# A change to a kernel

A Trainium2 kernel in raw Bass. Each change is traced through the code before it is run; then its result is given, and at the end why.

## The inputs

The reference program's inputs, by name, type and shape:

~~~text
x: float32 [128, 64, 512]
itok_B_1_198: int32 [128]
L0_cond_weights: float32 [200, 64, 64]
L0_ffn_W1: float32 [2048, 512]
L0_ffn_b1: float32 [2048]
L0_ffn_W2: float32 [512, 2048]
L0_ffn_b2: float32 [512]
~~~

## The kernel

This version passes the check below. Parts that the changes do not touch are left out, as marked.

~~~python
import concourse.bass as bass
from concourse import mybir
from concourse.alu_op_type import AluOpType as ALU
from contextlib import ExitStack
FP32 = mybir.dt.float32
FP16 = mybir.dt.float16
I32 = mybir.dt.int32
I16 = mybir.dt.int16
ACT = mybir.ActivationFunctionType
AX = mybir.AxisListType
RMAX = bass.bass_isa.ReduceOp.max
RADD = bass.bass_isa.ReduceOp.add
P = 128
def build(nc, x, cond, wcond, W1, b1, W2, b2, out):
    B, C, T = x.shape
    S = wcond.shape[0]
    H = W1.shape[0]
    ROWS = B * C
    R = 512
    NB = ROWS // R
    RT = R // P
    KT = T // P
    HT = H // P
    WCH = 4
    HC = HT // WCH
    LOADS = 8
    HL = HT // LOADS
    THRESHOLD, QMAX, EPS = 0.05, 7.0, 1e-8
    TOP = float(2 ** 14)
    TINY = float(2.0 ** -100)
    TINY0 = float(2.0 ** -55)
    EXPONENT = 0x7F800000
    MAGIC = 1.5 * 2 ** 23
    HB = 4
    BB = R // C
    HALF = BB // 2
    MASKED = 2
    COUNTS1 = {0: (0,), 1: (1, 2), 2: (3,)}
    AHEAD, EARLY = 3, 6
    AFTER = {0: [(1, 3)], 1: [(1, 4)], 2: [(1, 5)], 3: [(1, 6), (1, 7)], **{j: [(1, j + 4)] for j in range(4, 12)}}
    for j, more in {8: (0,), 9: (1,), 10: (2, 3), 11: (4,), 12: (5, 6), 13: (7, 8), 14: (9, 10), 15: (11,)}.items():
        AFTER[j] = AFTER.get(j, []) + [(2, n) for n in more]
    TURNED = 12
    ORDER = [(1, j) for j in range(AHEAD)] + [piece for j in range(HT) for piece in AFTER[j]] \
        + [(2, j) for j in range(TURNED, HT)]
    STORES = [1] * 8 + [2] * 6 + [1] * 2
    DIRECT = 2
    x_v = x.rearrange("b c t -> (b c) t").rearrange("(n p) t -> p n t", p=P)
    x_cbt = x.rearrange("b c t -> c b t")
    out_v = out.rearrange("b c t -> (b c) t").rearrange("(n p) t -> p n t", p=P)
# ... lines 51 to 54 left out
    with ctx:
        def sb(name, shape, dt):
            return ctx.enter_context(nc.sbuf_tensor(name, shape, dt))
        def pb(name, shape, dt):
            return ctx.enter_context(nc.psum_tensor(name, shape, dt))
        def sem(name):
            return ctx.enter_context(nc.semaphore(name))
        NY = NB - 2
        y = sb("y", [P, NY, RT, T], FP32)
        yx = sb("yx", [P, RT, T], FP32)
# ... lines 65 to 84 left out
        b1t = sb("b1t", [P, HT], FP32)
        st = sb("st", [P, 128], FP32)
        ymax = sb("ymax", [P, NB * RT], FP32)
        ALL = slice(0, 2)
        CUT = {0: [(slice(m, m + 1), slice(n, n + 1)) for m in (0, 1) for n in (0, 1)],
# ... lines 90 to 92 left out
        PIECES = [(b, m, n) for b in range(NB) for m, n in CUT.get(b, [(ALL, ALL)])]
        LAST_OF = {b: i for i, (b, _, _) in enumerate(PIECES)}
        BY_VECTOR = (0, 1, 3)
        def y_of(b):
            return y[:, b, :, :] if b < NY else (yx[:, :, :], psEnd[1])[b - NY]
        def y_piece(b, m, n):
            return (y_of(b) if b < NY else psEnd[b - NY]).rearrange("p (m n) t -> p m n t", m=2)[:, m, n, :]
        def q_piece(b, m, n):
            return y_piece(b, m, n).bitcast(I16).rearrange("p m n (t w) -> p m n t w", w=2)[:, :, :, :, 0]
        def x_piece(b, m, n):
            return xhalf[b][m.start] if b in xhalf else xtail[b][:, m, n, :]
# ... lines 104 to 106 left out
        def f16(ap):
            return ap.bitcast(FP16).rearrange("p s r t -> p (s r t)")
        w1abs = y[:, 0:4, :, :].rearrange("p s r t -> p (s r) t")
        w1s = y[:, 4:8, :, :].rearrange("p s r t -> p (s r) t")
        w2s = y[:, 8:12, :, :].rearrange("p s r t -> p (s r t)").rearrange("p (n h) -> p n h", n=RT)
        pos1 = f16(y[:, 12:14, :, :]).rearrange("p (j t) -> p j t", j=HT)
        mask1 = hsp[:, 0, :, :]
# ... lines 114 to 118 left out
        wdirect = ws[:, :, :, :].rearrange("p a b d -> p (a b d)").bitcast(FP32)\
            .rearrange("p (b r d) -> p b r d", b=DIRECT, d=C)
        ones_f, ramp, idf, wide_x = (yx[:, r, 0:P] for r in range(RT))
        wide_w, wide1, turned32 = (yx[:, r, P:2 * P] for r in range(3))
        cf = g[:, :, :]
        def place(ap):
            return ap.rearrange("p (m n t) -> p m n t", m=2, n=2)
# ... lines 126 to 137 left out
        APART = (6, 8, 9, 10, 11)
        XS = len(xtail)
# ... lines 140 to 142 left out
        def stat(n=1):
            s = [next(slots) for _ in range(n)]
            return st[:, s[0]:s[0] + n]
        wm1, wm2 = stat(LOADS), stat(RT)
        base, pcol, upper, pc64 = stat(), stat(), stat(), stat()
        m1, m1r, mxw0, mxw0r, bxw0, pxw0 = stat(), stat(), stat(2), stat(2), stat(2), stat(2)
        mx1, mx1r = stat(2), stat(2)
        mx2, mx2r = stat(), stat()
        dl1, nd1, dl2, nd2 = stat(), stat(), stat(), stat()
        rs1, rs1s, rs1r = stat(WCH), stat(), stat()
        n1, n1c, sm1, alpha1, alpha1p = stat(), stat(), stat(), stat(), stat()
# ... lines 154 to 157 left out
        n2, n2c, alpha2 = stat(), stat(), stat()
        pm, ms, mr = stat(KT), stat(2), stat(2)
        bc, pc, rc, s_c = stat(), stat(), stat(), stat()
        bh, bh2, ph, rh, s_h = stat(), stat(), stat(), stat(), stat()
        ascale, yscale = stat(), stat()
        ym, ymr, qs, qi = stat(), stat(), stat(), stat()
        magp, zero, first_gelu = stat(), stat(), stat()
        ps = pb("ps", [P, HB + 4, T], FP32)
        psH = ps[:, 0:HB, :]
        psC = ps[:, HB:HB + 2, :].rearrange("p i (k r) -> p (i k) r", k=KT // 2)
        psY = ps[:, HB + 2:, :]
        psCd = ps[:, HB:HB + 2, :].rearrange("p s (k r) -> p s k r", k=KT)
        psCd0 = psH[:, 0:2, :].rearrange("p s (k r) -> p s k r", k=KT)
        psN = ps[:, HB, :]
        psM = psY[:, 1, :].rearrange("p (q m) -> p q m", m=P)
        def direct(b, s):
            return [(xdirect[b][s * C:(s + 1) * C, 2 * h:2 * h + 2, :], x_cbt[:, bass.ds(b * BB + 4 * h + 2 * s, 2), :])
                    for h in range(2)]
        def rows_of_side(ap, half, s):
            first_row = (half * HALF + 2 * s) * C
            return ap[:, :, first_row:first_row + 2 * C]
        psEnd = [ps[:, 0:HB, :], ps[:, HB:, :]]
        cond_loaded, b1_loaded, b2_loaded = sem("cond_loaded"), sem("b1_loaded"), sem("b2_loaded")
        w1_loaded = [sem(f"w1_loaded{c}") for c in range(LOADS)]
        w2_loaded = [sem(f"w2_loaded{c}") for c in range(RT)]
        w_gathered = [sem("w_gathered0"), sem("w_gathered1")]
        pool_waited = sem("pool_waited")
        consts_made, idx_made, ids_made = sem("consts_made"), sem("idx_made"), sem("ids_made")
        b1_turned, zero_made = sem("b1_turned"), sem("zero_made")
        b1_ready, b1max_part, b1max_all = sem("b1_ready"), sem("b1max_part"), sem("b1max_all")
        wide_made, wide_turned = sem("wide_made"), sem("wide_turned")
        wd_gathered = [sem(f"wd_gathered{b}") for b in range(DIRECT)]
        c0_hi_made, c0_split = sem("c0_hi_made"), sem("c0_split")
        w1abs_made = sem("w1abs_made")
        relu_summed = sem("relu_summed")
        max2_part, max2_all = sem("max2_part"), sem("max2_all")
        sum1_part, sum1_all = sem("sum1_part"), sem("sum1_all")
        sum2_part, sum2_all = sem("sum2_part"), sem("sum2_all")
        delta1_ready = sem("delta1_ready")
        t1_made, t2_made = sem("t1_made"), sem("t2_made")
        w_turned, w_stored = sem("w_turned"), sem("w_stored")
        n1_counted, n2_counted = sem("n1_counted"), sem("n2_counted")
        n_read, n2_read = sem("n_read"), sem("n2_read")
        xd_loaded, xdirect_loaded = sem("xd_loaded"), sem("xdirect_loaded")
        xw_part, xw_all, xscale_ready = sem("xw_part"), sem("xw_all"), sem("xscale_ready")
        xhi_made, x_split = sem("xhi_made"), sem("x_split")
# ... lines 204 to 217 left out
        o_stored = sem("o_stored")
        block = ctx.enter_context(nc.Block())
        @block.sync
        def _(sp):
            def load_direct(b, sides):
                for s in sides:
                    for to, rows in direct(b, s):
                        sp.dma_start(to, rows).then_inc(xdirect_loaded, 16)
            def load_half(n, first_batch):
                for a in range(2):
                    sp.dma_start(xd[a * C:(a + 1) * C, :, :], x_cbt[:, bass.ds(first_batch, HALF), :])\
                        .then_inc(xd_loaded, 16)
            load_direct(0, (0,))
            for c in range(LOADS):
                sp.dma_start(w1s[:, c * HL:(c + 1) * HL, :], W1_v[:, c * HL:(c + 1) * HL, :]).then_inc(w1_loaded[c], 16)
            for n in range(RT):
                sp.dma_start(w2s[:, n, :], W2_v[:, n, :]).then_inc(w2_loaded[n], 16)
            sp.wait_ge(delta1_ready, 1)
            load_half(0, DIRECT * BB)
            sp.wait_ge(t1_made, HT // MASKED)
            sp.wait_ge(w1abs_made, LOADS)
            load_direct(1, (0, 1))
            with sp.Fori(1, 2 * (NB - DIRECT)) as n:
                sp.wait_ge(x_split, n)
                load_half(n, n * HALF + DIRECT * BB)
            def transfers(b, m, n):
                cut = [slice(i, i + 1) for i in range(m.start, m.stop)] if b in APART else [m]
                return [(slice(b * RT + 2 * c.start + n.start, b * RT + 2 * (c.stop - 1) + n.stop), x_piece(b, c, n), n) for c in cut]
            def rows_of(view, rows, n):
                return view[:, rows, :].rearrange("p (m n) t -> p m n t", n=n.stop - n.start)
            def load_tail(b):
                for rows, to, n in transfers(b, ALL, ALL):
                    sp.dma_start(to, rows_of(x_v, rows, n)).then_inc(xt_loaded[b], 16)
            def load_half_tail(b, h):
                m = slice(h, h + 1)
                sp.dma_start(x_piece(b, m, ALL), rows_of(x_v, slice(b * RT + 2 * h, b * RT + 2 * h + 2), ALL))\
                    .then_inc(xt_half_loaded[b][h], 16)
            sp.wait_ge(c_made, 2 * NB)
            load_tail(0)
            sp.wait_ge(h_summed, NB * HT - HT // 2)
            load_tail(1)
            sp.wait_ge(h_summed, NB * HT)
            for b in range(2, 4):
                load_tail(b)
            sp.wait_ge(y_moved, 1)
            sp.wait_ge(y_maxed, (NB - 1) * RT)
            load_tail(4)
            sp.wait_ge(h_split, NB * HT)
            load_tail(5)
            sp.wait_ge(quarters_used, 1)
            load_tail(6)
            sp.wait_ge(quarters_used, 2)
            load_tail(7)
            load_tail(8)
            sp.wait_ge(quarters_used, 3)
            load_tail(9)
            load_half_tail(10, 0)
            sp.wait_ge(eighth_used, 1)
            load_half_tail(10, 1)
            sp.wait_ge(y_summed, NB * RT)
            load_half_tail(11, 0)
            load_half_tail(11, 1)
            stores = 0
            for i, (b, m, n) in enumerate(PIECES):
                sp.wait_ge(o_made, i + 1)
                for rows, source, cols in transfers(b, m, n):
                    sp.dma_start(rows_of(out_v, rows, cols), source).then_inc(o_stored, 16)
                    stores += 1
                if i == LAST_OF[b] and b < NB - XS:
                    load_tail(b + XS)
            sp.wait_ge(o_stored, 16 * stores)
        @block.gpsimd
        def _(pool):
            def gather(b, columns):
                nc.gpsimd.tensor_copy(ids[:, :], columns).then_inc(ids_made, 1)
                pool.wait_ge(ids_made, b - DIRECT + 1)
                pool.sem_inc(pool_waited, 1)
                for j in range(BB):
                    nc.gpsimd.indirect_dma_start(
                        out=wg[:, j, :], out_offset=None, in_=w_rows[:, :],
                        in_offset=bass.IndirectOffsetOnAxis(ap=ids[:, j:j + 1], axis=0)).then_inc(w_gathered[j // HALF], 16)
            def gather_direct(b):
                for r in range(RT):
                    nc.gpsimd.indirect_dma_start(
                        out=wdirect[:, b, r, :], out_offset=None, in_=w_rows[:, :],
                        in_offset=bass.IndirectOffsetOnAxis(ap=idsd[:, b, r:r + 1], axis=0)).then_inc(wd_gathered[b], 16)
            pool.wait_ge(idx_made, 1)
            gather_direct(0)
            def all_max(part, count, out_ap, in_ap, all_sem):
                pool.wait_ge(part, count)
                pool.sem_inc(pool_waited, 1)
                nc.gpsimd.partition_all_reduce(out_ap, in_ap, P, RMAX).then_inc(all_sem, 1)
            def all_max_c(b):
                all_max(cmax_part, b, mr, ms, cmax_all)
            all_max(b1max_part, 1, mx1r[:, 1:2], mx1[:, 1:2], b1max_all)
            gather_direct(1)
            pool.wait_ge(sum1_part, 1)
            nc.gpsimd.partition_all_reduce(rs1r, rs1s, P, RADD).then_inc(sum1_all, 1)
            all_max(max2_part, 1, mx2r, mx2, max2_all)
            pool.wait_ge(sum2_part, 1)
            nc.gpsimd.partition_all_reduce(sum2r, sum2, P, RADD).then_inc(sum2_all, 1)
            def block_step(i, columns):
                all_max_c(i + 1)
                gather(i + 2, columns)
                for h in range(2):
                    all_max(xw_part, 2 * i + 1 + h, xwr, xw, xw_all)
            block_step(0, idx[:, 2 * BB:3 * BB])
            with pool.Fori(1, NB - 2) as i:
                pool.wait_ge(x_split, 2 * i)
                block_step(i, idx[:, bass.ds((i + 2) * BB, BB)])
            all_max_c(NB - 1)
            pool.wait_ge(ymax_part, 1)
            nc.gpsimd.partition_all_reduce(ymr, ym, P, RMAX).then_inc(ymax_all, 1)
        @block.tensor
        def _(pe):
            def condition(b, half):
                pe.wait_ge(x_split, 2 * (b - DIRECT) + half + 1)
                pe.wait_ge(c_copied, 2 * (b - 1) + half)
                for k in range(KT):
                    tk = slice(k * P, (k + 1) * P)
                    for j in range(HALF):
                        n = half * HALF + j
                        for a in range(2):
                            last = nc.tensor.matmul(psC[:, k, j * C:(j + 1) * C], xs[:, n, tk], ws[:, a, n, :],
                                                    start=(a == 0), stop=(a == 1))
                last.then_inc(c_made, 1)
            def condition_direct(b, half, bank):
                for k in range(KT):
                    for j in range(2):
                        for s in range(2):
                            side = slice(s * C, (s + 1) * C)
                            last = nc.tensor.matmul(bank[:, s, k, j * C:(j + 1) * C],
                                                    xdirect[b][side, 2 * half + j, k * P:(k + 1) * P],
                                                    wdirect[side, b, 2 * half + j, :], start=True, stop=True)
                last.then_inc(c_made, 1)
            def all_partitions(q, wide):
                nc.tensor.transpose(psM[:, q, :], wide, idf).then_inc(wide_turned, 1)
            def first(b, j, wait_bank=True, wait_c=True):
                if wait_bank:
                    pe.wait_ge(g_made, HT * b + j - HB + 1)
                for k in range(KT):
                    if wait_c and j == 0 and k % (KT // 2) == 0:
                        pe.wait_ge(c_split, 2 * (b - 1) + k // (KT // 2) + 1)
                    for a in range(2):
                        last = nc.tensor.matmul(psH[:, j % HB, :], T1T[:, k, j * P:(j + 1) * P], csp[:, a, k, :],
                                                start=(k == 0 and a == 0), stop=(k == KT - 1 and a == 1))
                last.then_inc(h_summed, 1)
            def second(b, r, wait_bank=True):
                if wait_bank:
                    pe.wait_ge(y_stored, RT * b + r - 1)
                for j in range(HT):
                    if r == 0:
                        pe.wait_ge(h_split, HT * b + j + 1)
                    for a in range(2):
                        last = nc.tensor.matmul(psY[:, r % 2, :], hsp[:, a, j, r * P:(r + 1) * P], T2T[:, j, :],
                                                start=(j == 0 and a == 0), stop=(j == HT - 1 and a == 1))
                last.then_inc(y_summed, 1)
            def count1(c):
                pe.wait_ge(t1_made, (c + 1) * HC // MASKED)
                for j in range(c * HC, (c + 1) * HC):
                    last = nc.tensor.matmul(psN, ones[:, :], mask1[:, j, :], start=(j == 0), stop=(j == HT - 1))
                if c == WCH - 1:
                    last.then_inc(n1_counted, 1)
            def count2():
                pe.wait_ge(t2_made, WCH)
                for n in range(RT):
                    for c in range(WCH):
                        hc = slice(c * T, (c + 1) * T)
                        nc.tensor.matmul(psN, ones[:, :], tern2[:, n, hc], start=(n == 0 and c == 0), stop=False)
                        last = nc.tensor.matmul(psN, twos[:, :], neg2[:, n, hc], start=False,
                                                stop=(n == RT - 1 and c == WCH - 1))
                last.then_inc(n2_counted, 1)
            def turn(n, pieces):
                if n >= 2:
                    pe.wait_ge(w_stored, n - 1)
                for q, piece in enumerate(pieces):
                    for m, (part, factor) in enumerate(piece):
                        last = nc.tensor.matmul(psY[:, n % 2, q * P:(q + 1) * P], part, factor[:, :],
                                                start=(m == 0), stop=(m == len(piece) - 1))
                last.then_inc(w_turned, 1)
            def turn1(j):
                pe.wait_ge(t1_made, j // MASKED + 1)
                tk = [slice(k * P, (k + 1) * P) for k in range(KT)]
                turn(ORDER.index((1, j)), [((pos1[:, j, t], ident2), (mask1[:, j, t], nident)) for t in tk])
            def turn2(j):
                pe.wait_ge(t2_made, j // HC + 1)
                turn(ORDER.index((2, j)), [((tern2[:, n, j * P:(j + 1) * P], ident),) for n in range(RT)])
            pe.wait_ge(consts_made, 1)
            pe.wait_ge(b1_loaded, 16)
            nc.tensor.transpose(psY[:, 0, 0:HT], b1r[:, :], idf[0:HT, 0:HT]).then_inc(b1_turned, 1)
            pe.wait_ge(wide_made, 1)
            all_partitions(0, wide_x)
            pe.wait_ge(wide_made, 2)
            all_partitions(1, wide_w)
            pe.wait_ge(xdirect_loaded, 64)
            pe.wait_ge(wd_gathered[0], 16 * RT)
            condition_direct(0, 0, psCd)
            condition_direct(0, 1, psCd0)
            pe.wait_ge(wide_made, 3)
            all_partitions(2, wide1)
            pe.wait_ge(b1_ready, 1)
            for j in range(AHEAD):
                turn1(j)
            pe.wait_ge(c0_split, 4)
            for j in range(HT):
                pe.wait_ge(w_stored, ORDER.index((1, j)) + 1)
                first(0, j, wait_bank=j >= HB, wait_c=False)
                for c in COUNTS1.get(j, ()):
                    count1(c)
                for weight, n in AFTER[j]:
                    turn1(n) if weight == 1 else turn2(n)
            for j in range(TURNED, HT):
                turn2(j)
            pe.wait_ge(n_read, 1)
            count2()
            pe.wait_ge(w_stored, 2 * HT)
            def block_step(i, first_block):
                if not first_block:
                    condition(i + 1, 0)
                second(i, 0, wait_bank=not first_block)
                if first_block:
                    pe.wait_ge(xdirect_loaded, 128)
                    pe.wait_ge(wd_gathered[1], 16 * RT)
                    pe.wait_ge(n2_read, 1)
                    condition_direct(1, 0, psCd)
                else:
                    condition(i + 1, 1)
                second(i, 1, wait_bank=not first_block)
                if first_block:
                    pe.wait_ge(c_copied, 1)
                    condition_direct(1, 1, psCd)
                for r in range(2, RT):
                    second(i, r)
# ... lines 451 to 453 left out
            with pe.Fori(1, NB - 1) as i:
                block_step(i, False)
            def last_second(r, j, last):
                for a in range(2):
                    ins = nc.tensor.matmul(psEnd[1][:, r, :], hsp[:, a, j, r * P:(r + 1) * P], T2T[:, j, :],
                                           start=(j == 0 and a == 0), stop=(last and a == 1))
                return ins
# ... lines 461 to 468 left out
            LATE = HT - 2
            def finish(r, from_j):
                for j in range(from_j, HT):
                    if r == 0:
                        pe.wait_ge(h_split, HT * (NB - 1) + j + 1)
                    ins = last_second(r, j, j == HT - 1)
                ins.then_inc(y_summed, 1)
            finish(0, 3 * HT // 4)
            finish(1, 3 * HT // 4)
            for r in (2, 3):
                for j in range(3 * HT // 4, LATE):
                    ins = last_second(r, j, False)
            ins.then_inc(eighth_used, 1)
            finish(2, LATE)
            finish(3, LATE)
        @block.scalar
        def _(act):
            act.dma_start(condb[:, :], cond.rearrange("(a b) -> a b", a=1).to_broadcast([P, B])).then_inc(cond_loaded, 16)
            for to, rows in direct(0, 1):
                act.dma_start(to, rows).then_inc(xdirect_loaded, 16)
            act.dma_start(b1r[:, :], b1.rearrange("(j p) -> j p", p=P)).then_inc(b1_loaded, 16)
            def copy_c(b, half):
                act.wait_ge(c_made, 2 * b + half + 1)
                rows = slice(half * HALF * C, (half + 1) * HALF * C)
                nc.scalar.activation(cf[:, :, rows], psC[:, :, :], ACT.Copy, scale=cinv[:, half:half + 1]).then_inc(c_copied, 1)
            def copy_c_direct(b, half):
                act.wait_ge(c_made, 2 * b + half + 1)
                nc.scalar.activation(rows_of_side(cf, half, 0), psCd[:, 0, :, :], ACT.Copy)
                nc.scalar.activation(rows_of_side(cf, half, 1), psCd[:, 1, :, :], ACT.Copy).then_inc(c_copied, 1)
            def high_c0(half, bank):
                act.wait_ge(cscale_ready, 1)
                act.wait_ge(c_made, half + 1)
                for s in range(2):
                    nc.scalar.activation(rows_of_side(csp[:, 0, :, :], half, s), bank[:, s, :, :], ACT.Copy, scale=s_c)\
                        .then_inc(c0_hi_made, 1)
            def high_x(n, half):
                act.wait_ge(xscale_ready, n + 1)
                js = slice(half * HALF, (half + 1) * HALF)
                nc.scalar.activation(xs[:, js, :], xd, ACT.Copy, scale=sxw[:, 0:1])
                nc.scalar.activation(ws[:, 0, js, :], wg[:, js, :], ACT.Copy, scale=sxw[:, 1:2]).then_inc(xhi_made, 1)
            def high_c(b):
                act.wait_ge(cscale_ready, b + 1)
                act.wait_ge(c_copied, 2 * b)
                for k in (slice(0, KT // 2), slice(KT // 2, KT)):
                    nc.scalar.activation(csp[:, 0, k, :], cf[:, k, :], ACT.Copy, scale=s_c).then_inc(chi_made, 1)
            def gelu(b, j, wait_slot=True):
                act.wait_ge(h_summed, HT * b + j + 1)
                if wait_slot:
                    act.wait_ge(h_split, HT * b + j - HB + 1)
                nc.scalar.activation(g[:, j % HB, :], psH[:, j % HB, :], ACT.Gelu, bias=b1t[:, j:j + 1],
                                     scale=ascale).then_inc(g_made, 1)
            def high_h(b, j):
                act.wait_ge(g_made, HT * b + j + 1)
                nc.scalar.activation(hsp[:, 0, j, :], g[:, j % HB, :], ACT.Copy, scale=s_h).then_inc(hhi_made, 1)
            def hidden(b, beside, wait_c=True):
                act.wait_ge(hscale_ready, b + 1)
                if wait_c:
                    act.wait_ge(c_split, 2 * b)
                for j in range(HT):
                    gelu(b, j, wait_slot=j >= HB)
                    if j:
                        high_h(b, j - 1)
                    beside(j)
                high_h(b, HT - 1)
            def store(n):
                weight, j = ORDER[n]
                act.wait_ge(w_turned, n + 1)
                if weight == 1:
                    nc.scalar.activation(T1T[:, :, j * P:(j + 1) * P],
                                         psY[:, n % 2, :].rearrange("p (k h) -> p k h", k=KT), ACT.Copy).then_inc(w_stored, 1)
                else:
                    nc.scalar.activation(T2T[:, j, :], psY[:, n % 2, :], ACT.Copy).then_inc(w_stored, 1)
            act.wait_ge(zero_made, 1)
            nc.scalar.activation(first_gelu, zero, ACT.Gelu)
            def absolute(c):
                act.wait_ge(w1_loaded[c], 16)
                nc.scalar.activation(w1abs[:, c * HL:(c + 1) * HL, :], w1s[:, c * HL:(c + 1) * HL, :], ACT.Abs)\
                    .then_inc(w1abs_made, 1)
            for c in range(5):
                absolute(c)
            high_c0(0, psCd)
            absolute(5)
            absolute(6)
            high_c0(1, psCd0)
            absolute(7)
            act.dma_start(b2b[:, :], b2.rearrange("(a n) -> a n", a=1).to_broadcast([P, T])).then_inc(b2_loaded, 16)
            act.wait_ge(delta1_ready, 1)
            act.wait_ge(w1abs_made, LOADS)
            def relu1(c):
                dump = T2T[:, c * HC:(c + 1) * HC, :]
                nc.scalar.activation(dump, w1abs[:, c * HC:(c + 1) * HC, :], ACT.Relu, bias=nd1,
                                     accum_out=rs1[:, c:c + 1]).then_inc(relu_summed, 1)
            relu1(0)
            store(0)
            store(1)
            relu1(1)
            store(2)
            relu1(2)
            store(3)
            relu1(3)
            act.wait_ge(relu_summed, WCH)
            for n in range(4, EARLY):
                store(n)
            def stores(j):
                done = EARLY + sum(STORES[:j])
                for n in range(done, done + STORES[j]):
                    store(n)
            hidden(0, stores, wait_c=False)
            for n in range(EARLY + sum(STORES), 2 * HT):
                store(n)
            act.wait_ge(h_split, HT)
            copy_c_direct(1, 0)
            def block_step(i, first_block=False, last=False):
                if not first_block:
                    act.wait_ge(h_split, HT * i + HT)
                    copy_c(i + 1, 0)
                copy_c_direct(1, 1) if first_block else copy_c(i + 1, 1)
                high_c(i + 1)
                if not last:
                    high_x(2 * i, 0)
                hidden(i + 1, lambda j: high_x(2 * i + 1, 1) if j == 5 and not last else None)
            block_step(0, first_block=True)
            with act.Fori(1, NB - 2) as i:
                block_step(i)
            block_step(NB - 2, last=True)
            act.wait_ge(y_stored, RT * (NB - 1))
            nc.scalar.activation(psEnd[0], yx[:, :, :], ACT.Copy).then_inc(y_moved, 1)
            act.wait_ge(q_ready, 1)
            act.wait_ge(y_moved, 1)
            for i, piece in enumerate(PIECES):
                if i not in BY_VECTOR:
                    nc.scalar.activation(y_piece(*piece), y_piece(*piece), ACT.Identity, scale=qi, bias=magp).then_inc(q_rounded, 1)
        @block.vector
        def _(dve):
            steps = [0]
            def link(ins):
                steps[0] += 1
                ins.then_inc(dve_step, 1)
                dve.wait_ge(dve_step, steps[0])
            def bits(ap):
                return ap.bitcast(I32)
            def max_c(b, lk):
                dve.wait_ge(c_copied, 2 * b)
                lk(nc.vector.tensor_reduce(pm, cf, AX.X, ALU.max, apply_absolute_value=True))
                nc.vector.tensor_reduce(ms[:, 0:1], pm, AX.X, ALU.max)
                nc.vector.tensor_reduce(ms[:, 1:2], pm, AX.X, ALU.add).then_inc(cmax_part, 1)
            def scale_c(b, lk):
                dve.wait_ge(cmax_all, b)
                lk(nc.vector.tensor_scalar(bc, mr[:, 0:1], TINY, None, ALU.max))
                lk(nc.vector.tensor_scalar(bits(pc), bits(bc), EXPONENT, None, ALU.bitwise_and))
                lk(nc.vector.reciprocal(rc, pc))
                nc.vector.tensor_scalar(s_c, rc, TOP, None, ALU.mult).then_inc(cscale_ready, 1)
            def scale_h(b, lk):
                lk(nc.vector.tensor_scalar(bh, mr[:, 1:2], alpha1p, mx1r[:, 1:2], ALU.mult, ALU.add))
                lk(nc.vector.tensor_scalar(bh2, bh, TINY, None, ALU.max))
                lk(nc.vector.tensor_scalar(bits(ph), bits(bh2), EXPONENT, None, ALU.bitwise_and))
                lk(nc.vector.reciprocal(rh, ph))
                nc.vector.tensor_scalar(s_h, rh, TOP, None, ALU.mult)
                nc.vector.tensor_scalar(ascale, pc, 1.0 / TOP, alpha1, ALU.mult, ALU.mult).then_inc(hscale_ready, 1)
            def low_c(b):
                dve.wait_ge(cscale_ready, b + 1)
                for h in range(2):
                    dve.wait_ge(chi_made, 2 * (b - 1) + h + 1)
                    k = slice(h * KT // 2, (h + 1) * KT // 2)
                    nc.vector.scalar_tensor_tensor(out=csp[:, 1, k, :].rearrange("p k r -> p (k r)"),
                                                   in0=cf[:, k, :].rearrange("p k r -> p (k r)"), scalar=s_c,
                                                   in1=csp[:, 0, k, :].rearrange("p k r -> p (k r)"),
                                                   op0=ALU.mult, op1=ALU.subtract).then_inc(c_split, 1)
            def low_h(b, j):
                dve.wait_ge(hhi_made, HT * b + j + 1)
                nc.vector.scalar_tensor_tensor(out=hsp[:, 1, j, :], in0=g[:, j % HB, :], scalar=s_h,
                                               in1=hsp[:, 0, j, :], op0=ALU.mult, op1=ALU.subtract).then_inc(h_split, 1)
            def store_y(b, r, tile_y, bank=None):
                dve.wait_ge(y_summed, RT * b + r + 1)
                nc.vector.scalar_tensor_tensor(out=tile_y, in0=psY[:, r % 2, :] if bank is None else bank, scalar=yscale, in1=b2b[:, :],
                                               op0=ALU.mult, op1=ALU.add).then_inc(y_stored, 1)
            def max_y(b, r, tile_y, slot, wait_last=True):
                dve.wait_ge(y_stored, RT * b + r + 1)
                if wait_last:
                    dve.wait_ge(y_maxed, RT * b + r)
                nc.vector.tensor_reduce(slot, tile_y, AX.X, ALU.max, apply_absolute_value=True).then_inc(y_maxed, 1)
            def ternary2(c):
                hc = slice(c * HC * P, (c + 1) * HC * P)
                link(nc.vector.tensor_scalar(neg2[:, :, hc], w2s[:, :, hc], nd2, None, ALU.is_lt))
                nc.vector.scalar_tensor_tensor(out=tern2[:, :, hc], in0=w2s[:, :, hc], scalar=dl2, in1=neg2[:, :, hc],
                                               op0=ALU.is_gt, op1=ALU.subtract).then_inc(t2_made, 1)
            def low_c0(half, s, bank):
                dve.wait_ge(c0_hi_made, 2 * half + s + 1)
                nc.vector.scalar_tensor_tensor(out=rows_of_side(csp[:, 1, :, :], half, s), in0=bank[:, s, :, :], scalar=s_c,
                                               in1=rows_of_side(csp[:, 0, :, :], half, s),
                                               op0=ALU.mult, op1=ALU.subtract).then_inc(c0_split, 1)
            def max_xw(n, half, b):
                dve.wait_ge(xd_loaded, 32 * n + 32)
                dve.wait_ge(w_gathered[half], 16 * HALF * (b - DIRECT) + 16 * HALF)
                js = slice(half * HALF, (half + 1) * HALF)
                nc.vector.tensor_reduce(xw[:, 0:1], xd, AX.XY, ALU.max, apply_absolute_value=True)
                nc.vector.tensor_reduce(xw[:, 1:2], wg[:, js, :], AX.XY, ALU.max, apply_absolute_value=True)\
                    .then_inc(xw_part, 1)
            def scale_xw(n, half, lk):
                dve.wait_ge(xw_all, n + 1)
                lk(nc.vector.tensor_scalar(bxw, xwr, TINY, None, ALU.max))
                lk(nc.vector.tensor_scalar(bits(pxw), bits(bxw), EXPONENT, None, ALU.bitwise_and))
                lk(nc.vector.reciprocal(rxw, pxw))
                nc.vector.tensor_scalar(sxw, rxw, TOP, None, ALU.mult).then_inc(xscale_ready, 1)
                lk(nc.vector.tensor_scalar(cinv[:, half:half + 1], pxw[:, 0:1], 1.0 / TOP, None, ALU.mult))
                lk(nc.vector.tensor_scalar(cinv[:, half:half + 1], cinv[:, half:half + 1], 1.0 / TOP, pxw[:, 1:2],
                                           ALU.mult, ALU.mult))
            def low_x(n, half):
                dve.wait_ge(xhi_made, n + 1)
                dve.wait_ge(xscale_ready, n + 1)
                js = slice(half * HALF, (half + 1) * HALF)
                def flat(ap):
                    return ap.rearrange("p b t -> p (b t)")
                low = flat(xs[C:P, js, :])
                nc.vector.scalar_tensor_tensor(out=low, in0=flat(xd[C:P, :, :]), scalar=sxw[C:P, 0:1], in1=low,
                                               op0=ALU.mult, op1=ALU.subtract)
                nc.vector.scalar_tensor_tensor(out=flat(ws[:, 1, js, :]), in0=flat(wg[:, js, :]), scalar=sxw[:, 1:2],
                                               in1=flat(ws[:, 0, js, :]), op0=ALU.mult, op1=ALU.subtract)\
                    .then_inc(x_split, 1)
# ... lines 688 to 700 left out
            link(nc.vector.tensor_tensor(idt, idt, condb[:, :], ALU.add))
            link(nc.vector.tensor_scalar(idt, idt, 0.0, float(S - 1), ALU.max, ALU.min))
            link(nc.vector.tensor_scalar(idx[:, :], idt, float(C), pc64, ALU.mult, ALU.add))
            by_side = idx[:, 0:DIRECT * BB].rearrange("p (g s j) -> p s g j", s=2, j=2)
            for s in range(2):
                side = slice(s * C, (s + 1) * C)
                last = nc.vector.tensor_copy(idsd[side, :, :].rearrange("p b (h j) -> p (b h) j", j=2), by_side[side, s, :, :])
            last.then_inc(idx_made, 1)
            nc.vector.tensor_scalar(idf, ramp, pcol, None, ALU.is_equal)
            nc.vector.memset(ones[:, :], 1.0)
            nc.vector.memset(twos[:, :], 2.0)
            nc.vector.tensor_scalar(ident[:, :], ramp, pcol, None, ALU.is_equal)
            nc.vector.tensor_scalar(ident2[:, :], ramp, pcol, 2.0, ALU.is_equal, ALU.mult)
            nc.vector.tensor_scalar(nident[:, :], ramp, pcol, -1.0, ALU.is_equal, ALU.mult).then_inc(consts_made, 1)
            def wide(to, column):
                nc.vector.tensor_scalar(to, ones_f, column, None, ALU.mult).then_inc(wide_made, 1)
            def max_w1(c):
                dve.wait_ge(w1_loaded[c], 16)
                return nc.vector.tensor_reduce(wm1[:, c:c + 1], w1s[:, c * HL:(c + 1) * HL, :], AX.XY, ALU.max,
                                               apply_absolute_value=True)
            dve.wait_ge(xdirect_loaded, 64)
            link(nc.vector.tensor_reduce(mxw0[:, 0:1], xdirect[0], AX.XY, ALU.max, apply_absolute_value=True))
            wide(wide_x, mxw0[:, 0:1])
            max_w1(0)
            dve.wait_ge(b1_turned, 1)
            nc.vector.tensor_copy(b1t[:, :], psY[:, 0, 0:HT]).then_inc(b1_ready, 1)
            dve.wait_ge(b1_ready, 1)
            nc.vector.tensor_reduce(mx1[:, 1:2], b1t[:, :], AX.X, ALU.max, apply_absolute_value=True).then_inc(b1max_part, 1)
            max_w1(1)
            dve.wait_ge(wd_gathered[0], 16 * RT)
            link(nc.vector.tensor_reduce(mxw0[:, 1:2], wdirect[:, 0, :, :], AX.XY, ALU.max, apply_absolute_value=True))
            wide(wide_w, mxw0[:, 1:2])
            max_w1(2)
            dve.wait_ge(wide_turned, 2)
            link(nc.vector.tensor_reduce(mxw0r, psM[:, 0:2, :], AX.X, ALU.max))
            link(nc.vector.tensor_scalar(bxw0, mxw0r, TINY0, None, ALU.max))
            link(nc.vector.tensor_scalar(bits(pxw0), bits(bxw0), EXPONENT, None, ALU.bitwise_and))
            link(nc.vector.tensor_scalar(pc, pxw0[:, 0:1], float(2 * C), pxw0[:, 1:2], ALU.mult, ALU.mult))
            link(nc.vector.reciprocal(rc, pc))
            nc.vector.tensor_scalar(s_c, rc, TOP, None, ALU.mult).then_inc(cscale_ready, 1)
            nc.vector.tensor_scalar(mr[:, 1:2], pc, float(2 * KT), None, ALU.mult)
            for c in range(3, LOADS):
                last = max_w1(c)
            link(last)
            link(nc.vector.tensor_reduce(m1, wm1, AX.X, ALU.max))
            wide(wide1, m1)
            dve.wait_ge(cscale_ready, 1)
            low_c0(0, 0, psCd)
            dve.wait_ge(wide_turned, 3)
            link(nc.vector.tensor_reduce(m1r, psM[:, 2, :], AX.X, ALU.max))
            nc.vector.tensor_scalar(dl1, m1r, THRESHOLD, None, ALU.mult)
            link(nc.vector.tensor_scalar(nd1, m1r, -THRESHOLD, None, ALU.mult))
            dve.sem_inc(delta1_ready, 1)
            def flat1(w, c):
                return w[:, c * MASKED:(c + 1) * MASKED, :].rearrange("p j t -> p (j t)")
            def masks1(c):
                nc.vector.tensor_scalar(flat1(mask1, c), flat1(w1abs, c), dl1, None, ALU.is_gt)
                nc.vector.tensor_scalar(flat1(pos1, c), flat1(w1s, c), dl1, None, ALU.is_gt).then_inc(t1_made, 1)
            dve.wait_ge(w1abs_made, LOADS)
            masks1(0)
            low_c0(0, 1, psCd)
            low_c0(1, 0, psCd0)
            low_c0(1, 1, psCd0)
            for c in range(1, HT // MASKED):
                masks1(c)
            def max_w2(n):
                dve.wait_ge(w2_loaded[n], 16)
                return nc.vector.tensor_reduce(wm2[:, n:n + 1], w2s[:, n, :], AX.X, ALU.max,
                                               apply_absolute_value=True)
            dve.wait_ge(relu_summed, WCH)
            nc.vector.tensor_reduce(rs1s, rs1, AX.X, ALU.add).then_inc(sum1_part, 1)
            dve.wait_ge(n1_counted, 1)
            nc.vector.tensor_reduce(n1, psN, AX.X, ALU.add).then_inc(n_read, 1)
            dve.wait_ge(n_read, 1)
            link(nc.vector.tensor_scalar(n1c, n1, 1.0, None, ALU.max))
            link(nc.vector.reciprocal(n1c, n1c))
            dve.wait_ge(sum1_all, 1)
            link(nc.vector.scalar_tensor_tensor(out=sm1, in0=n1, scalar=dl1, in1=rs1r, op0=ALU.mult, op1=ALU.add))
            link(nc.vector.tensor_scalar(alpha1, sm1, n1c, None, ALU.mult))
            link(nc.vector.tensor_scalar(alpha1p, alpha1, float(P), None, ALU.mult))
# ... lines 781 to 783 left out
            for n in range(RT):
                last = max_w2(n)
                if n >= 2:
                    low_h(0, n - 2)
            link(last)
            nc.vector.tensor_reduce(mx2, wm2, AX.X, ALU.max).then_inc(max2_part, 1)
            low_h(0, 2)
            dve.wait_ge(max2_all, 1)
# ... lines 792 to 799 left out
            for n in range(RT):
                link(nc.vector.scalar_tensor_tensor(out=dump_v, in0=w2s[:, n, :], scalar=1.0, in1=tern2[:, n, :],
                                                    op0=ALU.mult, op1=ALU.mult, accum_out=aw2[:, n:n + 1]))
                if n == 0:
                    dve.wait_ge(n2_counted, 1)
                    nc.vector.tensor_reduce(n2, psN, AX.X, ALU.add).then_inc(n2_read, 1)
            nc.vector.tensor_reduce(sum2, aw2, AX.X, ALU.add).then_inc(sum2_part, 1)
            dve.wait_ge(n2_read, 1)
            link(nc.vector.tensor_scalar(n2c, n2, 1.0, None, ALU.max))
# ... lines 809 to 842 left out
            def tiles_of(b):
                return lambda r: y_of(b)[:, r, :], lambda r: ymax[:, RT * b + r:RT * b + r + 1]
            block_step(0, *tiles_of(0), link, True)
            STEPS = 19
# ... lines 847 to 849 left out
                def lk(ins):
                    done[0] += 1
                    ins.then_inc(dve_step, 1)
                    dve.wait_ge(dve_step, STEPS * i + (start + done[0]))
# ... lines 854 to 862 left out
            dve.wait_ge(y_maxed, RT * NB)
            nc.vector.tensor_reduce(ym, ymax[:, :], AX.X, ALU.max).then_inc(ymax_part, 1)
            dve.wait_ge(ymax_all, 1)
            link(nc.vector.tensor_scalar(qs, ymr, 1.0 / QMAX, EPS, ALU.mult, ALU.add))
            nc.vector.reciprocal(qi, qs).then_inc(q_ready, 1)
            def rounded(i):
                nc.vector.tensor_scalar(y_piece(*PIECES[i]), y_piece(*PIECES[i]), qi, MAGIC, ALU.mult, ALU.add)\
                    .then_inc(q_rounded_vector, 1)
            def added(i):
                b = PIECES[i][0]
                if i in BY_VECTOR:
                    dve.wait_ge(q_rounded_vector, BY_VECTOR.index(i) + 1)
                else:
                    dve.wait_ge(q_rounded, i + 1 - sum(v < i for v in BY_VECTOR))
                if b in xhalf:
                    dve.wait_ge(xt_half_loaded[b][PIECES[i][1].start], 16)
                else:
                    dve.wait_ge(xt_loaded[b], 32 if b in APART else 16)
                nc.vector.scalar_tensor_tensor(out=x_piece(*PIECES[i]), in0=q_piece(*PIECES[i]), scalar=qs, in1=x_piece(*PIECES[i]),
                                               op0=ALU.mult, op1=ALU.add).then_inc(o_made, 1)
# ... lines 883 to 889 left out
_INS = ['x', 'itok_B_1_198', 'L0_cond_weights', 'L0_ffn_W1', 'L0_ffn_b1', 'L0_ffn_W2', 'L0_ffn_b2']
def kernel(**inputs):
# ... lines 892 to 898 left out
    for name in _INS:
        a = _np.ascontiguousarray(inputs[name])
        arrays[f"in_{name}"] = a
        args.append(nc.dram_tensor(f"in_{name}", a.shape, _mybir.dt.from_np(a.dtype), kind="ExternalInput").ap())
    out = nc.dram_tensor("out_0", arrays["in_x"].shape, FP32, kind="ExternalOutput").ap()
# ... lines 904 to 907 left out
~~~

## The check

Each version is built for the chip and then run in the instruction-level simulator with its race detector on. The run must end, and the outputs must be finite and agree with the reference within bounds. A version can fail by a data race, a semaphore race, a deadlock, NaN or inf, wrong values, a read of memory that it has not written, or a refusal by the build. The simulator fills memory that was never written with NaN and refuses most reads of bytes that still belong to an earlier tile.

## Change 1, to the kernel above

~~~diff
--- before.py
+++ after.py
@@ -35,7 +35,6 @@
     BB = R // C
     HALF = BB // 2
     MASKED = 2
-    COUNTS1 = {0: (0,), 1: (1, 2), 2: (3,)}
     AHEAD, EARLY = 3, 6
     AFTER = {0: [(1, 3)], 1: [(1, 4)], 2: [(1, 5)], 3: [(1, 6), (1, 7)], **{j: [(1, j + 4)] for j in range(4, 12)}}
     for j, more in {8: (0,), 9: (1,), 10: (2, 3), 11: (4,), 12: (5, 6), 13: (7, 8), 14: (9, 10), 15: (11,)}.items():
@@ -168,6 +167,7 @@
         psY = ps[:, HB + 2:, :]
         psCd = ps[:, HB:HB + 2, :].rearrange("p s (k r) -> p s k r", k=KT)
         psCd0 = psH[:, 0:2, :].rearrange("p s (k r) -> p s k r", k=KT)
+        psCd1 = psH[:, 2:4, :].rearrange("p s (k r) -> p s k r", k=KT)
         psN = ps[:, HB, :]
         psM = psY[:, 1, :].rearrange("p (q m) -> p q m", m=P)
         def direct(b, s):
@@ -185,7 +185,8 @@
         consts_made, idx_made, ids_made = sem("consts_made"), sem("idx_made"), sem("ids_made")
         b1_turned, zero_made = sem("b1_turned"), sem("zero_made")
         b1_ready, b1max_part, b1max_all = sem("b1_ready"), sem("b1max_part"), sem("b1max_all")
-        wide_made, wide_turned = sem("wide_made"), sem("wide_turned")
+        wide_made, wide_turned, wide_used = sem("wide_made"), sem("wide_turned"), sem("wide_used")
+        mask1_made = sem("mask1_made")
         wd_gathered = [sem(f"wd_gathered{b}") for b in range(DIRECT)]
         c0_hi_made, c0_split = sem("c0_hi_made"), sem("c0_split")
         w1abs_made = sem("w1abs_made")
@@ -227,12 +228,12 @@
                 for a in range(2):
                     sp.dma_start(xd[a * C:(a + 1) * C, :, :], x_cbt[:, bass.ds(first_batch, HALF), :])\
                         .then_inc(xd_loaded, 16)
-            load_direct(0, (0,))
             for c in range(LOADS):
                 sp.dma_start(w1s[:, c * HL:(c + 1) * HL, :], W1_v[:, c * HL:(c + 1) * HL, :]).then_inc(w1_loaded[c], 16)
+            load_direct(0, (0, 1))
             for n in range(RT):
                 sp.dma_start(w2s[:, n, :], W2_v[:, n, :]).then_inc(w2_loaded[n], 16)
-            sp.wait_ge(delta1_ready, 1)
+            sp.wait_ge(wide_used, 1)
             load_half(0, DIRECT * BB)
             sp.wait_ge(t1_made, HT // MASKED)
             sp.wait_ge(w1abs_made, LOADS)
@@ -373,7 +374,7 @@
                                                 start=(j == 0 and a == 0), stop=(j == HT - 1 and a == 1))
                 last.then_inc(y_summed, 1)
             def count1(c):
-                pe.wait_ge(t1_made, (c + 1) * HC // MASKED)
+                pe.wait_ge(mask1_made, c + 1)
                 for j in range(c * HC, (c + 1) * HC):
                     last = nc.tensor.matmul(psN, ones[:, :], mask1[:, j, :], start=(j == 0), stop=(j == HT - 1))
                 if c == WCH - 1:
@@ -406,24 +407,27 @@
             pe.wait_ge(b1_loaded, 16)
             nc.tensor.transpose(psY[:, 0, 0:HT], b1r[:, :], idf[0:HT, 0:HT]).then_inc(b1_turned, 1)
             pe.wait_ge(wide_made, 1)
-            all_partitions(0, wide_x)
+            all_partitions(2, wide1)
+            pe.wait_ge(b1_ready, 1)
+            count1(0)
+            count1(1)
             pe.wait_ge(wide_made, 2)
             all_partitions(1, wide_w)
+            pe.wait_ge(wide_made, 3)
+            all_partitions(0, wide_x)
             pe.wait_ge(xdirect_loaded, 64)
             pe.wait_ge(wd_gathered[0], 16 * RT)
-            condition_direct(0, 0, psCd)
-            condition_direct(0, 1, psCd0)
-            pe.wait_ge(wide_made, 3)
-            all_partitions(2, wide1)
-            pe.wait_ge(b1_ready, 1)
+            condition_direct(0, 0, psCd0)
+            condition_direct(0, 1, psCd1)
+            count1(2)
+            count1(3)
+            pe.wait_ge(wide_used, 1)
             for j in range(AHEAD):
                 turn1(j)
             pe.wait_ge(c0_split, 4)
             for j in range(HT):
                 pe.wait_ge(w_stored, ORDER.index((1, j)) + 1)
                 first(0, j, wait_bank=j >= HB, wait_c=False)
-                for c in COUNTS1.get(j, ()):
-                    count1(c)
                 for weight, n in AFTER[j]:
                     turn1(n) if weight == 1 else turn2(n)
             for j in range(TURNED, HT):
@@ -484,8 +488,6 @@
         @block.scalar
         def _(act):
             act.dma_start(condb[:, :], cond.rearrange("(a b) -> a b", a=1).to_broadcast([P, B])).then_inc(cond_loaded, 16)
-            for to, rows in direct(0, 1):
-                act.dma_start(to, rows).then_inc(xdirect_loaded, 16)
             act.dma_start(b1r[:, :], b1.rearrange("(j p) -> j p", p=P)).then_inc(b1_loaded, 16)
             def copy_c(b, half):
                 act.wait_ge(c_made, 2 * b + half + 1)
@@ -544,13 +546,8 @@
                 act.wait_ge(w1_loaded[c], 16)
                 nc.scalar.activation(w1abs[:, c * HL:(c + 1) * HL, :], w1s[:, c * HL:(c + 1) * HL, :], ACT.Abs)\
                     .then_inc(w1abs_made, 1)
-            for c in range(5):
+            for c in range(LOADS):
                 absolute(c)
-            high_c0(0, psCd)
-            absolute(5)
-            absolute(6)
-            high_c0(1, psCd0)
-            absolute(7)
             act.dma_start(b2b[:, :], b2.rearrange("(a n) -> a n", a=1).to_broadcast([P, T])).then_inc(b2_loaded, 16)
             act.wait_ge(delta1_ready, 1)
             act.wait_ge(w1abs_made, LOADS)
@@ -559,13 +556,13 @@
                 nc.scalar.activation(dump, w1abs[:, c * HC:(c + 1) * HC, :], ACT.Relu, bias=nd1,
                                      accum_out=rs1[:, c:c + 1]).then_inc(relu_summed, 1)
             relu1(0)
-            store(0)
-            store(1)
             relu1(1)
-            store(2)
             relu1(2)
-            store(3)
+            high_c0(0, psCd0)
             relu1(3)
+            high_c0(1, psCd1)
+            for n in range(4):
+                store(n)
             act.wait_ge(relu_summed, WCH)
             for n in range(4, EARLY):
                 store(n)
@@ -718,51 +715,58 @@
                 dve.wait_ge(w1_loaded[c], 16)
                 return nc.vector.tensor_reduce(wm1[:, c:c + 1], w1s[:, c * HL:(c + 1) * HL, :], AX.XY, ALU.max,
                                                apply_absolute_value=True)
+            for c in range(LOADS):
+                last = max_w1(c)
+                if c == 0:
+                    dve.wait_ge(b1_turned, 1)
+                    nc.vector.tensor_copy(b1t[:, :], psY[:, 0, 0:HT]).then_inc(b1_ready, 1)
+                    dve.wait_ge(b1_ready, 1)
+                    nc.vector.tensor_reduce(mx1[:, 1:2], b1t[:, :], AX.X, ALU.max, apply_absolute_value=True)\
+                        .then_inc(b1max_part, 1)
+            link(last)
+            link(nc.vector.tensor_reduce(m1, wm1, AX.X, ALU.max))
+            wide(wide1, m1)
+            dve.wait_ge(wd_gathered[0], 16 * RT)
+            link(nc.vector.tensor_reduce(mxw0[:, 1:2], wdirect[:, 0, :, :], AX.XY, ALU.max, apply_absolute_value=True))
+            wide(wide_w, mxw0[:, 1:2])
+            dve.wait_ge(wide_turned, 1)
+            link(nc.vector.tensor_reduce(m1r, psM[:, 2, :], AX.X, ALU.max))
+            nc.vector.tensor_scalar(dl1, m1r, THRESHOLD, None, ALU.mult)
+            link(nc.vector.tensor_scalar(nd1, m1r, -THRESHOLD, None, ALU.mult))
+            dve.sem_inc(delta1_ready, 1)
+            def flat1(w, c, size):
+                return w[:, c * size:(c + 1) * size, :].rearrange("p j t -> p (j t)")
+            def mask_w1(c):
+                nc.vector.tensor_scalar(flat1(mask1, c, HC), flat1(w1abs, c, HC), dl1, None, ALU.is_gt).then_inc(mask1_made, 1)
+            def positive_w1(c):
+                nc.vector.tensor_scalar(flat1(pos1, c, MASKED), flat1(w1s, c, MASKED), dl1, None, ALU.is_gt).then_inc(t1_made, 1)
+            dve.wait_ge(w1abs_made, LOADS)
+            mask_w1(0)
+            mask_w1(1)
             dve.wait_ge(xdirect_loaded, 64)
             link(nc.vector.tensor_reduce(mxw0[:, 0:1], xdirect[0], AX.XY, ALU.max, apply_absolute_value=True))
             wide(wide_x, mxw0[:, 0:1])
-            max_w1(0)
-            dve.wait_ge(b1_turned, 1)
-            nc.vector.tensor_copy(b1t[:, :], psY[:, 0, 0:HT]).then_inc(b1_ready, 1)
-            dve.wait_ge(b1_ready, 1)
-            nc.vector.tensor_reduce(mx1[:, 1:2], b1t[:, :], AX.X, ALU.max, apply_absolute_value=True).then_inc(b1max_part, 1)
-            max_w1(1)
-            dve.wait_ge(wd_gathered[0], 16 * RT)
-            link(nc.vector.tensor_reduce(mxw0[:, 1:2], wdirect[:, 0, :, :], AX.XY, ALU.max, apply_absolute_value=True))
-            wide(wide_w, mxw0[:, 1:2])
-            max_w1(2)
-            dve.wait_ge(wide_turned, 2)
+            mask_w1(2)
+            dve.wait_ge(wide_turned, 3)
             link(nc.vector.tensor_reduce(mxw0r, psM[:, 0:2, :], AX.X, ALU.max))
+            dve.sem_inc(wide_used, 1)
             link(nc.vector.tensor_scalar(bxw0, mxw0r, TINY0, None, ALU.max))
             link(nc.vector.tensor_scalar(bits(pxw0), bits(bxw0), EXPONENT, None, ALU.bitwise_and))
             link(nc.vector.tensor_scalar(pc, pxw0[:, 0:1], float(2 * C), pxw0[:, 1:2], ALU.mult, ALU.mult))
             link(nc.vector.reciprocal(rc, pc))
             nc.vector.tensor_scalar(s_c, rc, TOP, None, ALU.mult).then_inc(cscale_ready, 1)
             nc.vector.tensor_scalar(mr[:, 1:2], pc, float(2 * KT), None, ALU.mult)
-            for c in range(3, LOADS):
-                last = max_w1(c)
-            link(last)
-            link(nc.vector.tensor_reduce(m1, wm1, AX.X, ALU.max))
-            wide(wide1, m1)
+            mask_w1(3)
+            for c in range(4):
+                positive_w1(c)
             dve.wait_ge(cscale_ready, 1)
-            low_c0(0, 0, psCd)
-            dve.wait_ge(wide_turned, 3)
-            link(nc.vector.tensor_reduce(m1r, psM[:, 2, :], AX.X, ALU.max))
-            nc.vector.tensor_scalar(dl1, m1r, THRESHOLD, None, ALU.mult)
-            link(nc.vector.tensor_scalar(nd1, m1r, -THRESHOLD, None, ALU.mult))
-            dve.sem_inc(delta1_ready, 1)
-            def flat1(w, c):
-                return w[:, c * MASKED:(c + 1) * MASKED, :].rearrange("p j t -> p (j t)")
-            def masks1(c):
-                nc.vector.tensor_scalar(flat1(mask1, c), flat1(w1abs, c), dl1, None, ALU.is_gt)
-                nc.vector.tensor_scalar(flat1(pos1, c), flat1(w1s, c), dl1, None, ALU.is_gt).then_inc(t1_made, 1)
-            dve.wait_ge(w1abs_made, LOADS)
-            masks1(0)
-            low_c0(0, 1, psCd)
-            low_c0(1, 0, psCd0)
-            low_c0(1, 1, psCd0)
-            for c in range(1, HT // MASKED):
-                masks1(c)
+            low_c0(0, 0, psCd0)
+            low_c0(0, 1, psCd0)
+            positive_w1(4)
+            low_c0(1, 0, psCd1)
+            low_c0(1, 1, psCd1)
+            for c in range(5, HT // MASKED):
+                positive_w1(c)
             def max_w2(n):
                 dve.wait_ge(w2_loaded[n], 16)
                 return nc.vector.tensor_reduce(wm2[:, n:n + 1], w2s[:, n, :], AX.X, ALU.max,
~~~

### Trace

1. The diff in order.
- `COUNTS1` goes.
- `psCd1` names PSUM banks 2 and 3.
- Semaphores `wide_used` and `mask1_made` are new.
- SP loads W1 first, then both sides of `xdirect[0]`. `load_half(0)` waits on `wide_used`, not `delta1_ready`.
- `count1` waits on `mask1_made`.
- PE turns `wide1` first, runs counts 0 and 1, turns `wide_w` and `wide_x`, runs block 0's conditions into banks 0-3, then counts 2 and 3, then waits on `wide_used`.
- ACT drops two DMAs, runs all eight `absolute`, and moves `high_c0` among the relus and ahead of the stores.
- DVE finds the W1 maximum and `delta1_ready` first, splits the masks into `mask_w1` and `positive_w1`, and moves the x scale later.

2. Sizes: `R = 512`, `P = 128`, so `RT = 4`. `psM` splits a bank into 128-wide parts, `KT = 4`, and `ORDER` implies `HT = 16`. Then `HC = 4`, `HL = 2`, and `MASKED = 2` gives eight `t1_made` increments. `ps` covers eight banks: psH 0-3, psC 4-5, psY 6-7. psN is bank 4 and psM is bank 7.

3. Does `xdirect_loaded` still count right? SP sends two DMAs per side: 4 x 16 = 64. ACT's two are removed, so the waits for 64 still mean all of block 0. The next four DMAs bring 128 and wait for `t1_made` 8. The last `positive_w1` follows `low_c0`, which needs `c0_hi_made`, hence `c_made`, hence PE's own wait for 64. Later increments cannot satisfy the early waits.

4. Are the transposes numbered correctly? DVE makes `wide1`, `wide_w`, `wide_x` as `wide_made` 1, 2, 3; PE waits 1, 2, 3 and turns q = 2, 1, 0. DVE reads `psM[:, 2, :]` after `wide_turned` 1. Can PE write bank 7 during that read? `all_partitions(1, wide_w)` follows `count1(1)`, needing `mask1_made` 2. Those masks follow `link` on the `m1r` reduce, so the read is finished. The read of `psM[:, 0:2, :]` waits for 3. The next writer of bank 7 is `turn1(1)`, after `pe.wait_ge(wide_used, 1)`, incremented after the linked reduce. Bank 6 held b1, and `b1_ready` covers its reader.

5. Does the split count keep its sum? `count1(0)` starts psN with `start=(j == 0)`; j = 1..7 add. Two transposes then touch bank 7 and the conditions touch banks 0-3. The Trainium skill's PSUM page says that `first_mm` clears only the bank holding the output, so bank 4's bits survive. Counts 2 and 3 add j = 8..15 and stop at 15. No psCd use of bank 4 remains before the n1 read; `count2` waits for `n_read`.

6. Banks 0-3. ACT's `high_c0(0, psCd0)` reads bank 0 for s = 0 and bank 1 for s = 1. `low_c0(0, 0)` needs `c0_hi_made` 1 and reads bank 0 while ACT may read bank 1: distinct banks. Half 1 uses banks 2 and 3 likewise. `first(0, 0)` writes bank 0 only after `c0_split` 4, by when both engines' reads are done. `first(0, 2)` into bank 2 lies behind the same wait.

7. Masks. `mask_w1(c)` writes j = 4c..4c+3, c = 0..3, covering 16; `count1(c)` waits for c+1. `positive_w1(c)` writes 2c, 2c+1. `turn1(j)` waits for `j // 2 + 1` for pos1; its mask1 read follows PE's `mask1_made` 4 wait in `count1(3)`. All masks follow `w1abs_made` 8 and linked `nd1`; `dl1`, issued before it on a strict FIFO engine, is finished too. hsp is later overwritten by `high_h`, behind `hscale_ready` and `h_summed`, so after the counts and each turn.

8. Deadlock at the head? DVE reaches `wide_made` 1 and 2 from loads and `wd_gathered[0]`, with `idx_made` earlier. PE gives `wide_turned` 1. Masks 0 and 1 need only ACT's absolutes, which wait on loads. PE counts, turns q1, then q0 once DVE has made `wide_x`; DVE needs no PE result between mask 1 and `wide_x`. DVE then passes 3 and gives `cscale_ready`, mask 3 and `t1_made` 1-4 without PE. PE gives `c_made` 1 and 2. ACT, after relus 0-2, passes `high_c0(0)`, then relu 3, then `high_c0(1)`, giving `c0_hi_made` 4 and letting DVE reach `c0_split` 4.

9. Deadlock at the stores? `turn1(2)` waits `w_stored` 1, given by `store(0)` after `w_turned` 1. `store(3)` needs piece 3, turned after `first(0, 0)`, which needs `c0_split` 4 and `w_stored` 1. ACT already issued all of `high_c0`, so this moves. Pieces 4 and 5 follow `first(0, 1)` and `first(0, 2)`; `turn` 5 needs `w_stored` 4. `n1_counted` needs only masks. The chain ends.

10. DVE scalars. `link(last)` covers all eight columns of wm1 since VectorE is a strict FIFO; m1, mxw0, m1r and the scale chain are each linked before use. Links number eleven here before and after, so `steps` is unchanged. `s_c` reaches ACT through `cscale_ready`.

11. Is `load_half(0)` safe? The declaration of `xd` is left out. If it lies on `yx`, the idf and wide reads end by `wide_turned` 3, before `wide_used`. The old wait also implied block 0's conditions were over; the new one does not. That matters only if xd shares bytes with `xdirect[0]`.

12. Similarly `relu1` dumps into T2T and `mask_w1(0)` writes hsp before `xdirect[0]` is read. Its placement is left out. If it lay under T2T or under `mask1`, the part `hsp[:, 0, :, :]` that `mask_w1(0)` writes, those writes would race. The printed `wdirect` lies on `ws`. Where `xdirect[0]` lies is unresolved, and no printed line shows an overlap.

13. `load_direct(1, ...)` still waits for `t1_made` 8 and `w1abs_made` 8, so DVE's and ACT's reads of w1s are over. `mask_w1(3)` precedes the last `positive_w1` on the FIFO, so DVE's w1abs reads are over too.

14. Forecast: every printed count, bank and order closes. The riskiest new access is the second transpose into bank 7 beside DVE's `m1r` read, closed by `pe.wait_ge(mask1_made, c + 1)` behind the linked read. The remaining doubt is the hidden place of `xdirect[0]`, where a fault would be a data race.

Verdict before the run: it passes the check (chance of passing: 80 in 100).

### Result

The version passed the check. It also gave the right result on a Trainium2 chip.

## Why change 1 passed

A near version failed with a data race:

~~~text
RaceCondition: Single-core race (core 0)
READ(yx) without proper synchronization with prior op WRITE(yx) that updates xd_loaded to 16, but this READ only waited on xd_loaded >= 0. The prior op is SDMA packets on HWDGE queue of SP (qSPDynamicHW) engines 0,1,2,3,4,5,6,7,8,9,10,11,12,13,14,15 (#16 on engine 0).
Prior Instruction I-69 :  SP DMACopy wait:S[delta1_ready]>=1 out=[dt.float32@yx_set:[[2048, 64], [512, 4], [1, 512]]] in=[dt.float32@in_x_set+524288:[[512, 64], [32768, 4], [1, 512]]] queue=qSPDynamicHW mode=Copy oob_is_err=True cce_op=AluOpType.bypass single_packet=False ant_dge_precooked=False  update:S[xd_loaded]+=16
[cut]
~~~

From that version to this one:

~~~diff
--- before.py
+++ after.py
@@ -234,5 +234,5 @@
             for n in range(RT):
                 sp.dma_start(w2s[:, n, :], W2_v[:, n, :]).then_inc(w2_loaded[n], 16)
-            sp.wait_ge(delta1_ready, 1)
+            sp.wait_ge(wide_used, 1)
             load_half(0, DIRECT * BB)
             sp.wait_ge(t1_made, HT // MASKED)
~~~

The easiest place to break was the first x load. The message shows I-69, issued behind `S[delta1_ready]>=1`, writing `yx` with a full 4 x 512 row per partition. `idf`, `ones_f`, `wide_w`, `wide1` and `wide_x` are all slices of `yx`.

In the kernel before the change, `delta1_ready` came after `dve.wait_ge(wide_turned, 3)`, so all three transposes were over. The change moves it behind `dve.wait_ge(wide_turned, 1)`. `wide(wide_x, ...)` and the transposes of `wide_w` and `wide_x` can then still read `yx`. In the near version the load waited on that early signal and raced with a read of `yx`. The message does not name the reader; it is likely one of these.

This version waits on `wide_used`. DVE increments it after `dve.wait_ge(wide_turned, 3)` and the linked reduce of `psM[:, 0:2, :]`. A transpose increments only on completion, and PE waits for `wide_made` 3, so those reads have ended. The message reports only that a read of `yx` and the DMA's write are not ordered. That the DMA must wait until a semaphore shows the last readers done is inferred from it and from the order in the code.

The trace in hindsight. The forecast was right. Step 11 decided it: it named the `yx` readers and `wide_turned` 3, though only as an "if", because the declaration of `xd` is left out; the message confirms that the load writes `yx`. Step 14 ranked bank 7 above this place.

Step 8 is false twice. "from loads and `wd_gathered[0]`": DVE also waits for PE's `b1_turned` 1. "need only ACT's absolutes": masks 0 and 1 also need `dl1`, hence `wide_turned` 1. Both are reachable, so no cycle follows. Step 9 is also wrong that `n1_counted` "needs only masks": `count1(3)` stands on PE's queue behind the waits for `wide_made` 3, `xdirect_loaded` 64 and `wd_gathered[0]`. Those are reachable too.

The recount in step 10 holds: eleven links before and after. Steps 11 and 12 left open where `xdirect[0]` lies; the simulator's pass found no race there, and the right chip result is separate evidence.

To carry over. When a signal is moved earlier in a reordered prologue, list each wait that used it, and check that a load into shared scratch still waits for the last of that scratch's readers, here all three transposes.
